# A change to a kernel

A Trainium2 kernel in raw Bass. Each change is traced through the code before it is run; then its result is given, and at the end why.

## The inputs

The reference program's inputs, by name, type and shape:

~~~text
x: float32 [4, 512, 512]
ctx_2048: float32 [4, 1601, 512]
L0_attn_Wi: float32 [512, 512]
L0_attn_Wf: float32 [512, 512]
L0_attn_Wg: float32 [512, 512]
L0_attn_Wo: float32 [512, 512]
L0_attn_gnorm_w: float32 [512]
L0_xattn_Wq: float32 [512, 512]
L0_xattn_Wk: float32 [512, 512]
L0_xattn_Wv: float32 [512, 512]
L0_ffn_w_ln1: float32 [512]
L0_ffn_wq: float32 [512, 512]
L0_ffn_bq: float32 [512]
L0_ffn_wk: float32 [512, 512]
L0_ffn_bk: float32 [512]
L0_ffn_wv: float32 [512, 512]
L0_ffn_bv: float32 [512]
L0_ffn_wo: float32 [512, 512]
L0_ffn_w_ln2: float32 [512]
L0_ffn_w_router: float32 [512, 8]
L0_ffn_w_gate_e: float32 [8, 512, 352]
L0_ffn_w_up_e: float32 [8, 512, 352]
L0_ffn_w_down_e: float32 [8, 352, 512]
L0_ffn_w_sh_gate: float32 [512, 1408]
L0_ffn_w_sh_up: float32 [512, 1408]
L0_ffn_w_sh_down: float32 [1408, 512]
L0_ffn_w_sh_eg: float32 [512, 1]
~~~

## The kernel

This version passes the check below. Parts that the changes do not touch are left out, as marked.

~~~python
from contextlib import ExitStack
import numpy as np
import concourse.bass as bass
from concourse import mybir
F32 = mybir.dt.float32
F32R = mybir.dt.float32r
BF16 = mybir.dt.bfloat16
ALU = mybir.AluOpType
ACT = mybir.ActivationFunctionType
AX_X = mybir.AxisListType.X
P = 128
B, T, H = 4, 512, 512
KC = H // P
# ... lines 14 to 17 left out
CT = -(-CTX // P)
# ... lines 19 to 23 left out
SH, SD = 16, 32
# ... lines 25 to 27 left out
class Count:
    def __init__(self, eng, sem, base=0):
        self.eng, self.sem, self.base, self.n = eng, sem, base, 0
    def done(self, ins):
        ins.then_inc(self.sem, 1)
        self.n += 1
        return self.n
    def wait(self, n=None):
        self.eng.wait_ge(self.sem, self.base + (self.n if n is None else n))
def apart(eng, sem, value, s_apart):
    eng.wait_ge(sem, value)
    eng.sem_inc(s_apart, 1)
# ... lines 40 to 50 left out
    def sem(self, *names):
        got = [self.nc.alloc_semaphore(self.tag + n) for n in names]
        self.sems += got
        return got if len(got) > 1 else got[0]
# ... lines 55 to 76 left out
def layernorm(dve, X, row, stats, mv, ve, rstd, own, s_ve, s_rstd, s_apart, it, tiles=TT):
    for t in range(tiles):
        own.done(dve.bn_stats(stats[:, t, :], one(X[:, bass.ds(row(t), 1), :])))
    apart(dve, own.sem, own.base + own.n, s_apart)
    for t in range(tiles):
        own.done(dve.bn_aggr(mv[:, t, :], stats[:, t, :]))
    own.wait()
    dve.tensor_scalar(ve[:], mv[:, :, 1], 1e-5, None, ALU.add).then_inc(s_ve, 1)
    dve.wait_ge(s_rstd, it + 1)
    for t in range(tiles):
        xt = one(X[:, bass.ds(row(t), 1), :])
        own.done(dve.tensor_scalar(xt, xt, mv[:, t, 0:1], rstd[:, t:t + 1], ALU.subtract, ALU.mult))
    own.wait()
def hgrn(nc, X, ident, d):
    with ExitStack() as stack:
# ... lines 92 to 117 left out
        s_apart = m.sem("apart")
# ... lines 119 to 150 left out
        def _(pool):
            pool.memset(half[:], -0.5).then_inc(s_const, 1)
            pool.wait_ge(s_const, 2)
            with pool.Fori(0, B) as b:
                own = Count(pool, s_pool, b * (KC - 1))
                for t in range(KC):
                    pool.wait_ge(s_o, b * KC + t + 1)
                    if t == 0:
                        pool.wait_ge(s_ss, b + 1)
                        pool.tensor_tensor(sumsq[:, 0, :], o[:, 0, :], o[:, 0, :], ALU.mult).then_inc(s_acc, 1)
                    else:
                        pool.wait_ge(s_acc, b * KC + t)
                        own.done(pool.tensor_tensor(osq[:], o[:, t % 2, :], o[:, t % 2, :], ALU.mult))
                        own.wait()
                        pool.tensor_tensor(sumsq[:, t % 2, :], sumsq[:, (t - 1) % 2, :], osq[:], ALU.add).then_inc(s_acc, 1)
# ... lines 166 to 196 left out
        def _(dve):
            dve.memset(ones[:], 1.0).then_inc(s_const, 1)
            dve.sem_inc(s_free, 2)
            dve.sem_inc(s_z, 1)
            dve.wait_ge(s_gw, 16)
            def split_lo(i):
                dve.wait_ge(s_whi, i + 1)
                dve.tensor_tensor(w_lo[i][:], w_raw[i % 2][:], w_hi[i][:], ALU.subtract).then_inc(s_wlo, 1)
            def x_split(b):
                dve.wait_ge(s_xhi, b + 1)
                dve.tensor_tensor(x_lo[:], x_raw[:], x_hi[:], ALU.subtract).then_inc(s_xlo, 1)
# ... lines 208 to 213 left out
            with dve.Fori(0, B) as b:
                own = Count(dve, s_dve, b * per)
                for t in range(KC):
# ... lines 217 to 219 left out
                    own.done(dve.tensor_tensor(v[:], gi[:], sig[:, q, 0, :], ALU.mult))
                    own.wait()
                    dve.wait_ge(s_sig, n * 4 + 3)
                    own.done(dve.tensor_tensor(v[:], v[:], sig[:, q, 2, :], ALU.mult))
                    own.wait()
                    if t >= 2:
                        dve.wait_ge(s_acc, n - 1)
                    dve.tensor_tensor_scan(o[:, q, :], sig[:, q, 1, :], v[:], 0.0, ALU.mult, ALU.add).then_inc(s_o, 1)
                    dve.wait_ge(s_sig, n * 4 + 4)
                    dve.tensor_tensor(sg[:], gg[:], sig[:, q, 3, :], ALU.mult).then_inc(s_free, 1)
                    dve.wait_ge(s_o, n + 1)
                    dve.wait_ge(s_free, n + 3)
                    dve.scalar_tensor_tensor(og[:, q, :], o[:, q, :], gw[:, t:t + 1], sg[:], ALU.mult, ALU.mult).then_inc(s_og, 1)
                    dve.wait_ge(s_ohi, n + 1)
                    dve.tensor_tensor(o_lo[:, t, :], og[:, q, :], o_hi[:, t, :], ALU.subtract).then_inc(s_olo, 1)
# ... lines 235 to 237 left out
                dve.tensor_scalar(ms[:], ss_bank[:, 0:TT], 1.0 / H, 1e-5, ALU.mult, ALU.add).then_inc(s_ms, 1)
                dve.wait_ge(s_r, b + 1)
                for t in range(TT):
                    xt = one(X[:, bass.ds(b * TT + t, 1), :])
                    dve.wait_ge(s_y, b * TT + t + 1)
                    dve.scalar_tensor_tensor(xt, y_bank[t], rr[:, t:t + 1], xt, ALU.mult, ALU.add).then_inc(s_z, 1)
                apart(dve, s_z, b * TT + TT + 1, s_apart)
                layernorm(dve, X, lambda t: b * TT + t, stats, mv, ve, rstd, own, s_ve, s_rstd, s_apart, b)
                assert own.n == per, own.n
        @block.tensor
        def _(pe):
            pe.sem_inc(s_ss, 1)
            pe.sem_inc(s_proj, 1)
            pe.wait_ge(s_const, 2)
            with pe.Fori(0, B) as b:
# ... lines 253 to 271 left out
                for t in range(TT):
                    ts = slice(t * P, (t + 1) * P)
                    last = product3(pe, y_bank[t][:], lambda c: o_hi[:, c, ts], lambda c: o_lo[:, c, ts],
# ... lines 275 to 277 left out
                pe.sem_inc(s_proj, 1)
def queries(nc, X, Qn, ident, d):
    with ExitStack() as stack:
# ... lines 281 to 293 left out
        s_apart = m.sem("apart")
# ... lines 295 to 312 left out
        def _(act):
            act.wait_ge(s_w, 16)
            act.activation(w_hi[:], w_raw[:], ACT.Copy).then_inc(s_whi, 1)
            with act.Fori(0, B) as b:
                apart(act, s_T, b * KC + KC, s_apart)
# ... lines 318 to 328 left out
        def _(dve):
            dve.sem_inc(s_qn, 2)
            dve.sem_inc(s_lo, KC)
            dve.sem_inc(s_ms, 2)
            dve.wait_ge(s_whi, 1)
            dve.tensor_tensor(w_lo[:], w_raw[:], w_hi[:], ALU.subtract).then_inc(s_wlo, 1)
            with dve.Fori(0, B) as b:
                own = Count(dve, s_dve, b * TT)
                for k in range(KC):
                    dve.wait_ge(s_hi, b * KC + k + 1)
                    dve.tensor_tensor(x_lo[:, k, :], bank[k][:], x_hi[:, k, :], ALU.subtract).then_inc(s_lo, 1)
                def normalise(t):
# ... lines 341 to 343 left out
                    dve.tensor_tensor(dst, src, rr[:, t % 2, :].unsqueeze(2).to_broadcast([P, XH, XD]), ALU.mult).then_inc(s_qn, 1)
                for t in range(TT):
                    dve.wait_ge(s_sq, b * TT + t + 1)
                    own.done(dve.tensor_reduce(red[:], sq[:, t % 2, :].rearrange("p (h e) -> p h e", e=XD), AX_X, ALU.add))
                    own.wait()
                    dve.tensor_scalar(ms[:, t % 2, :], red[:], 1.0 / XD, 1e-6, ALU.mult, ALU.add).then_inc(s_ms, 1)
# ... lines 350 to 354 left out
        def _(pe):
            pe.sem_inc(s_T, KC)
            pe.sem_inc(s_q, TT)
            pe.wait_ge(s_wlo, 1)
            with pe.Fori(0, B) as b:
# ... lines 360 to 366 left out
                for t in range(TT):
                    ts = slice(t * P, (t + 1) * P)
                    pe.wait_ge(s_qn, b * TT + t + 1)
                    product3(pe, bank[4 + t % 2][:], lambda c: x_hi[:, c, ts], lambda c: x_lo[:, c, ts],
                             lambda c: w_hi[:, c, :], lambda c: w_lo[:, c, :], KC).then_inc(s_q, 1)
def cross_attention(nc, X, Qn, ident, ident16, d):
    HW = HH * XD
    JOBS = TT + CT
    UNITS = 2 * CT
    with ExitStack() as stack:
# ... lines 377 to 397 left out
        on = m.sb("on", [P, TT, HG, XD])
# ... lines 399 to 404 left out
        s_apart = m.sem("apart")
# ... lines 406 to 414 left out
        s_ve, s_rstd, s_own, s_red = m.sem("ve", "rstd", "own", "red")
        block = stack.enter_context(nc.Block())
        n_slot = [(CT + 1) // 2, CT // 2]
        def nested(eng, body, after=None):
# ... lines 419 to 446 left out
        def _(sp):
# ... lines 448 to 451 left out
            weights(slice(0, 1), 0)
# ... lines 453 to 465 left out
        def _(pool):
            pool.memset(half[:], -0.5).then_inc(s_const, 1)
            pool.memset(half4[:], -0.5).then_inc(s_const, 1)
            pool.sem_inc(s_wlo, 1)
            pool.wait_ge(s_const, 2)
            def weights(n):
                for i in range(2):
                    ks = slice(i * KC // 2, (i + 1) * KC // 2)
# ... lines 474 to 476 left out
                    pool.tensor_tensor(w_lo[:, ks], w_raw[:], w_hi[:, ks], ALU.subtract).then_inc(s_wlo, 1)
# ... lines 478 to 491 left out
        def _(act):
            def body(b, hf, it):
# ... lines 494 to 519 left out
                for g in range(NG):
                    for u in range(UNITS):
                        lu = g * UNITS + u
                        kt, lt = u // 2, g * CT + u // 2
                        act.wait_ge(s_sc, it * NG * UNITS + lu + 1)
# ... lines 525 to 529 left out
        def _(dve):
# ... lines 531 to 535 left out
            dve.sem_inc(s_oc, 1)
            dve.sem_inc(s_lo, 1)
            dve.sem_inc(s_xo, 1)
            def body(b, hf, it):
                own = Count(dve, s_own, it * 2 * NG + b * 3 * TT)
                for s in range(STEPS + 1):
                    for n, j in tiles(s, SPLIT):
# ... lines 543 to 545 left out
                        dve.tensor_tensor(c_lo[:, n % 2], c_raw[n % 2], c_hi[:, n % 2], ALU.subtract).then_inc(s_lo, 1)
# ... lines 547 to 550 left out
                    for n, j in tiles(s, NORM):
# ... lines 552 to 555 left out
                        dve.tensor_tensor(kn[:, j % 2, :].rearrange("p (h e) -> p h e", e=XD),
                                          kv_bank[n % 4][:, 0:HW].rearrange("p (h e) -> p h e", e=XD),
                                          rr[:, n % 3, :].unsqueeze(2).to_broadcast([P, HH, XD]), ALU.mult).then_inc(s_kn, 1)
                    for j in jobs(s, HIGH):
# ... lines 560 to 565 left out
                        dve.tensor_tensor(rest[:, j % 2, :].rearrange("p (h e) -> p h e", e=XD), source(j, b, hf), h0, ALU.subtract).then_inc(s_R, 1)
                    for j in jobs(s, MID):
# ... lines 568 to 570 left out
                        dve.tensor_tensor(slots(parts, "L", j)[:, :, 0, :], rest[:, j % 2, :].rearrange("p (h e) -> p h e", e=XD), m0, ALU.subtract).then_inc(s_L, 1)
                    for n, j in tiles(s, SQUARE):
                        dve.wait_ge(s_sq, it * CT + n + 1)
                        dve.tensor_reduce(red[:], sq[:].rearrange("p (h e) -> p h e", e=XD), AX_X, ALU.add).then_inc(s_red, 1)
# ... lines 575 to 577 left out
                        dve.tensor_scalar(ms[:, n % 3, :], red[:], 1.0 / XD, 1e-6, ALU.mult, ALU.add).then_inc(s_ms, 1)
                        dve.wait_ge(s_ms, it * CT + n + 1)
                for g in range(NG):
# ... lines 581 to 585 left out
                    own.done(dve.reciprocal(rec[:].rearrange("p (t g) -> p t g", t=TT), ot[:, :, :, XD]))
                    own.wait()
                    own.done(dve.tensor_tensor(on[:].rearrange("p t g e -> p (t g) e"), ot_bank[:].rearrange("p (q e) -> p q e", e=32)[:, :, 0:XD],
                                               rec[:].unsqueeze(2).to_broadcast([P, TT * HG, XD]), ALU.mult))
                    own.wait()
                    xo = X[:, bass.ds(b * TT, TT), bass.ds(hf * HW + g * HG * XD, HG * XD)]
                    dve.tensor_tensor(xo, xo, on[:].rearrange("p t g e -> p t (g e)"), ALU.add).then_inc(s_xo, 1)
                    dve.wait_ge(s_xo, gi + 2)
            def after(b):
                own = Count(dve, s_own, (b * 2 + 2) * 2 * NG + b * 3 * TT)
                layernorm(dve, X, lambda t: b * TT + t, stats, mv, ve, rstd, own, s_ve, s_rstd, s_apart, b)
            nested(dve, body, after)
        @block.tensor
        def _(pe):
            pe.sem_inc(s_pv, 1)
            pe.wait_ge(s_ones, 4)
            def body(b, hf, it):
# ... lines 603 to 623 left out
                def scores(g, u):
                    lu = g * UNITS + u
                    if lu >= 3:
                        pe.wait_ge(s_ex, it * NG * UNITS + lu - 2)
                    for j in range(2):
                        h = g * HG + 2 * (u % 2) + j
                        mm = pe.matmul(score_banks[lu % 3][:, j, :], kT[:, h, (u // 2) * P:(u // 2 + 1) * P], qT[:, h, :], start=True, stop=True)
                    mm.then_inc(s_sc, 1)
                def turn(g):
                    gi = it * NG + g
                    pe.wait_ge(s_oc, gi + 2)
                    pe.wait_ge(s_xo, gi + 1)
                    for t in range(TT):
                        tr = pe.transpose(ot_bank[:, t * P:(t + 1) * P], oT[:, t * P:(t + 1) * P], ident[:])
                    tr.then_inc(s_ot, 1)
                for u in range(3):
                    scores(0, u)
                for lt in range(NG * CT):
                    g, kt = divmod(lt, CT)
                    for u in (2 * lt + 3, 2 * lt + 4):
                        if u < NG * UNITS:
                            scores(*divmod(u, UNITS))
                    pe.wait_ge(s_ex, it * NG * UNITS + 2 * lt + 2)
                    if kt == 0:
                        pe.wait_ge(s_oc, it * NG + g + 1)
                    for j in range(HG):
                        mm = pe.matmul(o_bank[32 * j:32 * j + XD + 1, :], vx[:, kt, g * HG + j, :], prob[:, lt % 2, j, :],
                                       start=kt == 0, stop=kt == CT - 1)
                    mm.then_inc(s_pv, 1)
                    if kt == 2 and g:
                        turn(g - 1)
                turn(NG - 1)
            nested(pe, body)
def self_attention(nc, X, x0, ident, ident16, d):
    HPC = P // SD
    PER = 2 * TT
    UNITS = KC * PER
    SCALE = SD ** -0.5
    BLOCKS = TT * (TT + 1) // 2
    with ExitStack() as stack:
        m = Memory(nc, stack, "s_")
        names = ["wq", "wk", "wv", "wo"]
        w_hi = [m.sb(f"w_hi{i}", [P, KC, H], F32R) for i in range(4)]
        w_lo = [m.sb(f"w_lo{i}", [P, KC, H], F32R) for i in range(4)]
        w1 = m.sb("w1", [P, KC])
        bqk = m.sb("bqk", [P, 2, KC])
        bv = m.sb("bv", [P, H])
        cos = m.sb("cos", [P, T])
        sin = m.sb("sin", [P, T])
        h_hi = m.sb("h_hi", [P, KC, T], F32R)
        h_lo = m.sb("h_lo", [P, KC, T], F32R)
        v = m.sb("v", [P, TT, H])
        qk = m.sb("qk", [P, T])
        turned = m.sb("turned", [P, T])
        tcos = m.sb("tcos", [P, T])
        rot = m.sb("rot", [P, 2, T])
        q_hi = m.sb("q_hi", [P, 2, T], F32R)
        q_lo = m.sb("q_lo", [P, 2, T], F32R)
        k_hi = m.sb("k_hi", [P, HPC, T], F32R)
        k_lo = m.sb("k_lo", [P, HPC, T], F32R)
        p = m.sb("p", [P, 2, 2, T])
        junk = m.sb("junk", [P, H], BF16)
        pT = m.sb("pT", [P, HPC, BLOCKS * P])
        xs = pT[:, 0:2, :].rearrange("p a n -> p (a n)")[:, 0:TT * H].rearrange("p (t n) -> p t n", t=TT)
        w_raw = pT[:, 2:4, :].rearrange("p a n -> p (a n)")[:, 0:KC * H].rearrange("p (k n) -> p k n", k=KC)
        a_hi = m.sb("a_hi", [P, KC, T], F32R)
        a_lo = m.sb("a_lo", [P, KC, T], F32R)
        neg = m.sb("neg", [P, P], BF16)
        half = m.sb("half", [P, TT])
        ss = m.sb("ss", [P, TT])
        ms = m.sb("ms", [P, TT])
        rr = m.sb("rr", [P, TT])
        top = m.sb("top", [P, 2])
        bias = m.sb("bias", [P, 2, 2])
        rs = m.sb("rs", [P, 2, 2])
        rc = m.sb("rc", [P, 2])
        psum, bank = m.banks()
        s_apart = m.sem("apart")
        sc_banks = [psum[:, 2 * i:2 * i + 2, :] for i in range(2)]
        tr_banks, o_bank, qk_bank = psum[:, 4:6, :], bank[6], bank[7]
        h_bank, out_bank, v_bank = bank[0:4], bank[4:6], bank[6:8]
        s_const, s_zero, s_ld, s_saved = m.sem("const", "zero", "ld", "saved")
# ... lines 706 to 712 stand in the diff
        block = stack.enter_context(nc.Block())
        DUE = {0: [(0, 2)], 1: [(0, 3)], 2: [(1, "project q")], 3: [(1, "project k")], 5: [(1, "q"), (1, 0)], 6: [(1, 1)]}
        FIRST = ("project q", "project k", "q", 0, 1, 2, 3)
        NEXT_SQUARES, NEXT_MEAN = UNITS - 6, UNITS - 4
        def chunk_events(n):
            c, r = divmod(n, PER)
            return [(c + dc, what) for dc, what in DUE.get(r, []) if c + dc < KC and (c or dc)]
        def unit(n):
            return n // PER, n // TT % 2, n % TT
        def batches(eng, batch):
            with eng.Fori(0, B - 1) as b:
                batch(b, False)
            batch(B - 1, True)
        @block.sync
        def _(sp):
            for dst, src in ((w1, "w1"), (bqk, "bqk"), (bv, "bv"), (cos, "cos"), (sin, "sin")):
                sp.dma_start(dst[:], d[src]).then_inc(s_ld, 16)
            for i in range(4):
                dst = w_raw if i % 2 else xs
                if i >= 2:
                    sp.wait_ge(s_wlo, i - 1)
                sp.dma_start(dst, d[names[i]].rearrange("(k p) n -> p k n", p=P)).then_inc(s_w[i], 16)
            sp.dma_start(x0.rearrange("p (t n) -> p t n", t=B * TT), X[:]).then_inc(s_saved, 16)
        @block.gpsimd
        def _(pool):
            pool.memset(half[:], -0.5).then_inc(s_const, 1)
            pool.memset(neg[:], 0.0).then_inc(s_const, 1)
# ... lines 740 to 755 stand in the diff
        @block.scalar
        def _(act):
            for i in range(4):
                act.wait_ge(s_w[i], 16)
                act.activation(w_hi[i][:], w_raw if i % 2 else xs, ACT.Copy).then_inc(s_whi, 1)
            act.wait_ge(s_ld, 80)
            act.wait_ge(s_wlo, 4)
            act.wait_ge(s_zero, 2)
            def squares(b):
                for t in range(TT):
                    act.activation(junk[:], one(X[:, bass.ds(b * TT + t, 1), :]), ACT.Square, accum_out=ss[:, t:t + 1]).then_inc(s_ss, 1)
                    act.wait_ge(s_ss, b * TT + t + 1)
            def normalise(b):
                apart(act, s_r, b + 1, s_apart)
                for t in range(TT):
                    act.activation(xs[:, t, :], one(X[:, bass.ds(b * TT + t, 1), :]), ACT.Copy, scale=rr[:, t:t + 1]).then_inc(s_xs, 1)
                for k in range(KC):
                    act.wait_ge(s_T, b * KC + k + 1)
                    act.activation(h_hi[:, k, :], h_bank[k], ACT.Copy, scale=w1[:, k:k + 1]).then_inc(s_hhi, 1)
            squares(0)
            normalise(0)
            def batch(b, last):
                def event(c, what):
                    if what in ("project q", "project k"):
                        i = what == "project k"
                        n = b * 2 * KC + 2 * c + i
                        act.wait_ge(s_qk, n + 1)
                        act.wait_ge(s_rot, n + 1)
                        act.activation(qk[:], qk_bank, ACT.Identity, bias=bqk[:, int(i), c:c + 1]).then_inc(s_qb, 1)
                    elif what == "q":
                        act.wait_ge(s_rot, b * 2 * KC + 2 * c + 2)
                        act.activation(q_hi[:, c % 2, :], rot[:, 0, :], ACT.Copy).then_inc(s_qhi, 1)
                    else:
                        r = slice(32 * what, 32 * what + 32)
                        act.wait_ge(s_rot, b * 2 * KC + 2 * c + 3)
                        if c:
                            act.wait_ge(s_sc, b * UNITS + (c - 1) * PER + (what // 2 + 1) * TT)
                        act.activation(k_hi[r, what, :], rot[r, 1, :], ACT.Copy).then_inc(s_khi, 1)
                for e in FIRST:
                    event(0, e)
                for n in range(UNITS + 3):
                    if 0 <= (u := n - 2) < UNITS:
                        c, j, t = unit(u)
                        act.wait_ge(s_tr, b * UNITS + u + 1)
                        if j == 0 and t == 0 and c:
                            act.wait_ge(s_o, b * KC + c)
                        at = t * (t + 1) // 2 * P
                        L = (t + 1) * P
                        act.activation(pT[:, 2 * j:2 * j + 2, at:at + L], tr_banks[:, :, 0:L], ACT.Copy).then_inc(s_ev, 1)
                    if n < UNITS:
                        L = (n % TT + 1) * P
                        act.wait_ge(s_nb, b * UNITS + n + 1)
                        if n >= 2:
                            act.wait_ge(s_tr, b * UNITS + n - 1)
                        for j in range(2):
                            act.activation(p[:, n % 2, j, 0:L], sc_banks[n % 2][:, j, 0:L], ACT.Exp, bias=bias[:, n % 2, j:j + 1],
                                           scale=SCALE, accum_out=rs[:, n % 2, j:j + 1]).then_inc(s_ex, 1)
                        for e in chunk_events(n):
                            event(*e)
                        if n == NEXT_SQUARES:
                            if not last:
                                squares(b + 1)
                    if 0 <= n - 3 < UNITS and (n - 3) % PER == PER - 1:
                        c = (n - 3) // PER
                        act.wait_ge(s_o, b * KC + c + 1)
                        act.activation(a_hi[:, c, :], o_bank, ACT.Copy).then_inc(s_ahi, 1)
                if not last:
                    normalise(b + 1)
            batches(act, batch)
        @block.vector
# ... lines 826 to 832 stand in the diff
                dve.tensor_tensor(w_lo[i][:], w_raw if i % 2 else xs, w_hi[i][:], ALU.subtract).then_inc(s_wlo, 1)
            dve.wait_ge(s_ld, 80)
            dve.wait_ge(s_zero, 2)
            dve.wait_ge(s_saved, 16)
            def mean(b):
                dve.wait_ge(s_ss, b * TT + TT)
                dve.tensor_scalar(ms[:], ss[:], 1.0 / H, 1e-6, ALU.mult, ALU.add).then_inc(s_ms, 1)
            def low_parts(b):
                for k in range(KC):
                    dve.wait_ge(s_hhi, b * KC + k + 1)
                    dve.scalar_tensor_tensor(h_lo[:, k, :], h_bank[k], w1[:, k:k + 1], h_hi[:, k, :], ALU.mult, ALU.subtract).then_inc(s_hlo, 1)
# ... lines 844 to 879 stand in the diff
                        g = b * UNITS + n
                        dve.wait_ge(s_sc, g + 1)
                        dve.reduce_max(top[:], sc_banks[n % 2][:, :, 0:L], AX_X).then_inc(s_top, 1)
                        dve.wait_ge(s_top, g + 1)
                        if n >= 2:
                            dve.wait_ge(s_ex, 2 * (g - 1))
                        dve.tensor_scalar(bias[:, n % 2, :], top[:], -SCALE, None, ALU.mult).then_inc(s_nb, 1)
                        dve.wait_ge(s_nb, g + 1)
                    if 0 <= (u := n - 1) < UNITS:
                        L = (u % TT + 1) * P
                        g = b * UNITS + u
                        dve.wait_ge(s_ex, 2 * (g + 1))
                        dve.reciprocal(rc[:], rs[:, u % 2, :]).then_inc(s_rc, 1)
                        dve.wait_ge(s_rc, g + 1)
                        pu = p[:, u % 2, :, 0:L]
# ... lines 895 to 902 stand in the diff
                    if 0 <= n - 3 < UNITS and (n - 3) % PER == PER - 1:
                        c = (n - 3) // PER
                        dve.wait_ge(s_ahi, b * KC + c + 1)
                        dve.tensor_tensor(a_lo[:, c, :], o_bank, a_hi[:, c, :], ALU.subtract).then_inc(s_alo, 1)
                def residual(t):
                    xt = one(X[:, bass.ds(b * TT + t, 1), :])
                    dve.wait_ge(s_y, b * TT + t + 1)
                    dve.tensor_tensor(xt, xt, out_bank[t % 2], ALU.add).then_inc(s_x, 1)
                residual(0)
                residual(1)
                if not last:
                    low_parts(b + 1)
                residual(2)
                residual(3)
            batches(dve, batch)
        @block.tensor
        def _(pe):
            pe.wait_ge(s_const, 3)
            pe.wait_ge(s_wlo, 4)
            def turn(b):
                for k in range(KC):
                    for t in range(TT):
                        pe.wait_ge(s_xs, b * TT + t + 1)
                        tr = pe.transpose(h_bank[k][:, t * P:(t + 1) * P], xs[:, t, k * P:(k + 1) * P], ident[:])
                    tr.then_inc(s_T, 1)
            turn(0)
            def batch(b, last):
                pe.wait_ge(s_hlo, b * KC + KC)
                h = (lambda c: h_hi[:, c, :], lambda c: h_lo[:, c, :])
                for t in range(TT):
                    ts = slice(t * P, (t + 1) * P)
                    if t >= 2:
                        pe.wait_ge(s_vs, b * TT + t - 1)
                    product3(pe, v_bank[t % 2], lambda c: h_hi[:, c, ts], lambda c: h_lo[:, c, ts],
                             lambda c: w_hi[2][:, c, :], lambda c: w_lo[2][:, c, :], KC).then_inc(s_v, 1)
                pe.wait_ge(s_vs, b * TT + TT)
                pe.wait_ge(s_x, b * TT + 1)
                def project(c, i):
                    fs = slice(c * P, (c + 1) * P)
                    if c or i:
                        pe.wait_ge(s_qb, b * 2 * KC + 2 * c + i)
                    product3(pe, qk_bank, lambda k: w_hi[i][:, k, fs], lambda k: w_lo[i][:, k, fs], *h, KC).then_inc(s_qk, 1)
                def weighted(c):
                    pe.wait_ge(s_ev, b * UNITS + (c + 1) * PER)
                    if c:
                        pe.wait_ge(s_alo, b * KC + c)
                    for t in range(TT):
                        at = t * (t + 1) // 2
                        for kt in range(t + 1):
                            for j in range(HPC):
                                hd = c * HPC + j
                                mm = pe.matmul(o_bank[32 * j:32 * j + 32, t * P:(t + 1) * P], v[:, kt, hd * SD:(hd + 1) * SD],
                                               pT[:, j, (at + kt) * P:(at + kt + 1) * P], start=kt == 0, stop=kt == t)
                    mm.then_inc(s_o, 1)
                project(0, 0)
                project(0, 1)
                for n in range(UNITS + 2):
                    if n < UNITS:
                        c, pair, t = unit(n)
                        L = (t + 1) * P
                        ts = slice(t * P, L)
                        if pair == 0 and t == 0:
                            pe.wait_ge(s_qlo, b * KC + c + 1)
                        if t == 0:
                            pe.wait_ge(s_klo, (b * KC + c) * HPC + 2 * pair + 2)
                        if n >= 2:
                            pe.wait_ge(s_ex, 2 * (b * UNITS + n - 1))
                        for i in range(2):
                            j = 2 * pair + i
                            out = sc_banks[n % 2][:, i, 0:L]
                            pe.matmul(out, q_hi[:, c % 2, ts], k_hi[:, j, 0:L], start=True, stop=False)
                            pe.matmul(out, q_hi[:, c % 2, ts], k_lo[:, j, 0:L], start=False, stop=False)
                            pe.matmul(sc_banks[n % 2][:, i, ts], ident16[:], neg[:], start=False, stop=False, skip_group_check=True)
                            mm = pe.matmul(out, q_lo[:, c % 2, ts], k_hi[:, j, 0:L], start=False, stop=True)
                        mm.then_inc(s_sc, 1)
                        for c, what in chunk_events(n):
                            if what in ("project q", "project k"):
                                project(c, int(what == "project k"))
                    if 0 <= (u := n - 2) < UNITS:
                        pe.wait_ge(s_pn, b * UNITS + u + 1)
                        if u >= 1:
                            pe.wait_ge(s_ev, b * UNITS + u)
                        for i in range(2):
                            for kt in range(u % TT + 1):
                                ks = slice(kt * P, (kt + 1) * P)
                                tr = pe.transpose(tr_banks[:, i, ks], p[:, u % 2, i, ks], ident[:])
                        tr.then_inc(s_tr, 1)
                    if 0 <= (u := n - 3) < UNITS and u % PER == PER - 1:
# ... lines 991 to 993 left out
                for t in range(TT):
                    ts = slice(t * P, (t + 1) * P)
                    if t >= 2:
                        pe.wait_ge(s_x, b * TT + t)
                    product3(pe, out_bank[t % 2], lambda c: a_hi[:, c, ts], lambda c: a_lo[:, c, ts],
# ... lines 999 to 1003 left out
def moe(nc, X, x0, ident, d, out):
    GU, DN = KC * MI, len(IT) * H
    NR = NEXP + 1
    with ExitStack() as stack:
# ... lines 1008 to 1043 left out
        s_apart = m.sem("apart")
# ... lines 1045 to 1049 left out
        s_lg, s_lc, s_own, s_ex, s_mid, s_sg = m.sem("lg", "lc", "own", "ex", "mid", "sg")
# ... lines 1051 to 1053 left out
        s_in, s_add = m.sem("in", "add")
# ... lines 1055 to 1075 left out
        def _(pool):
            pool.memset(half[:], -0.5).then_inc(s_const, 1)
            pool.wait_ge(s_const, 1)
            pool.sem_inc(s_add, 1)
            with pool.Fori(0, B) as b:
# ... lines 1081 to 1084 left out
                pool.tensor_tensor(X[:, bass.ds(b * TT, TT), :], X[:, bass.ds(b * TT, TT), :], x_in, ALU.add).then_inc(s_add, 1)
# ... lines 1086 to 1089 left out
        def _(act):
            act.wait_ge(s_ld, 32)
            act.activation(wr_hi[:], wr, ACT.Copy).then_inc(s_wrhi, 1)
            with act.Fori(0, B) as b:
                apart(act, s_T, b * KC + KC, s_apart)
                for t in range(TT):
                    act.activation(xs[:, t, :], one(X[:, bass.ds(b * TT + t, 1), :]), ACT.Square, accum_out=ss[:, t:t + 1]).then_inc(s_ss, 1)
                apart(act, s_r, b + 1, s_apart)
# ... lines 1098 to 1139 left out
        def _(dve):
            dve.sem_inc(s_uplo, 1)
            dve.sem_inc(s_dnlo, 1)
            dve.sem_inc(s_t1, 1)
            dve.sem_inc(s_a, 2)
            dve.sem_inc(s_x, TT)
            dve.sem_inc(s_hlo, KC)
            dve.wait_ge(s_wrhi, 1)
            dve.tensor_tensor(wr_lo[:], wr, wr_hi[:], ALU.subtract).then_inc(s_wr, 1)
            with dve.Fori(0, B) as b:
                dve.wait_ge(s_ss, b * TT + TT)
                dve.tensor_scalar(ms[:], ss[:], 1.0 / H, 1e-6, ALU.mult, ALU.add).then_inc(s_ms, 1)
                for k in range(KC):
                    dve.wait_ge(s_hhi, b * KC + k + 1)
                    dve.scalar_tensor_tensor(h_lo[:, k, bass.ds(b * T, T)], h_bank[k], w2[:, k:k + 1], h_hi[:, k, bass.ds(b * T, T)], ALU.mult, ALU.subtract).then_inc(s_hlo, 1)
# ... lines 1155 to 1158 left out
            own = Count(dve, s_own)
            dve.wait_ge(s_lc, 2 * B)
            own.done(dve.tensor_reduce(small[:], logit[:, :, 0:NEXP], AX_X, ALU.max))
            own.wait()
            dve.tensor_tensor(prob[:], logit[:, :, 0:NEXP], small[:].unsqueeze(2).to_broadcast([P, NTILE, NEXP]), ALU.subtract).then_inc(s_mid, 1)
            dve.wait_ge(s_ex, 1)
            own.done(dve.tensor_reduce(small[:], prob[:], AX_X, ALU.add))
            own.wait()
            own.done(dve.reciprocal(small[:], small[:]))
            own.wait()
            own.done(dve.tensor_tensor(prob[:], prob[:], small[:].unsqueeze(2).to_broadcast([P, NTILE, NEXP]), ALU.mult))
            own.wait()
            own.done(dve.memset(rank[:], 0.0))
            own.wait()
            for j in range(NEXP):
                pj = prob[:, :, j:j + 1]
                if j:
                    own.done(dve.tensor_tensor(above[:, :, 0:j], pj.to_broadcast([P, NTILE, j]), prob[:, :, 0:j], ALU.is_gt))
                if j + 1 < NEXP:
                    own.done(dve.tensor_tensor(above[:, :, j + 1:NEXP], pj.to_broadcast([P, NTILE, NEXP - j - 1]), prob[:, :, j + 1:NEXP], ALU.is_ge))
                own.wait()
                if j:
                    own.done(dve.tensor_tensor(rank[:, :, 0:j], rank[:, :, 0:j], above[:, :, 0:j], ALU.add))
                if j + 1 < NEXP:
                    own.done(dve.tensor_tensor(rank[:, :, j + 1:NEXP], rank[:, :, j + 1:NEXP], above[:, :, j + 1:NEXP], ALU.add))
                own.wait()
            own.done(dve.tensor_scalar(above[:], rank[:], 2.0, None, ALU.is_lt))
            own.wait()
            dve.tensor_tensor(comb[:, :, 0:NEXP], prob[:], above[:], ALU.mult).then_inc(s_route, 1)
            dve.wait_ge(s_route, 1)
            dve.wait_ge(s_sg, NE - NEXP)
            def split_up(e, par):
                dve.wait_ge(s_uphi, e + 1)
                dve.tensor_tensor(up_lo[:, par], up_raw[:], up_hi[:, par], ALU.subtract).then_inc(s_uplo, 1)
            def split_down(e):
                dve.wait_ge(s_dnhi, e + 1)
                dve.tensor_tensor(dn_lo[:], dn_raw[:], dn_hi[:], ALU.subtract).then_inc(s_dnlo, 1)
# ... lines 1196 to 1198 left out
            with dve.Fori(0, NE // 2) as pair:
                for par in range(2):
                    e = pair * 2 + par
                    def down(g):
                        for t in range(TT):
# ... lines 1204 to 1206 left out
                            dve.scalar_tensor_tensor(X[:, q, :], y_bank[t], weight, X[:, q, :], ALU.mult, ALU.add).then_inc(s_x, 1)
                    for g in range(B):
                        for i, (r0, rows) in enumerate(IT):
# ... lines 1210 to 1212 left out
                            dve.tensor_tensor(act_f[0:rows, :], gate[0:rows, :], sig[0:rows, :], ALU.mult).then_inc(s_t1, 1)
                            dve.wait_ge(s_t1, n + 2)
                            dve.wait_ge(s_gu, n * 2 + 2)
                            dve.tensor_tensor(act_f[0:rows, :], act_f[0:rows, :], up[0:rows, :], ALU.mult).then_inc(s_a, 1)
                            dve.wait_ge(s_ahi, n + 1)
                            dve.tensor_tensor(a_lo[0:rows, g % 2, i, :], act_f[0:rows, :], a_hi[0:rows, g % 2, i, :], ALU.subtract).then_inc(s_alo, 1)
                            if par and g == B - 1 and i == NI - 1:
                                apart(dve, s_alo, n + 1, s_apart)
# ... lines 1221 to 1235 left out
            with dve.Fori(0, B) as b:
                own = Count(dve, s_own2, b * 3 * TT)
                layernorm(dve, X, lambda t: b * TT + t, stats, mv, ve, rstd, own, s_ve, s_rstd, s_apart, b)
                dve.sem_inc(s_fin, 1)
        @block.tensor
        def _(pe):
            pe.sem_inc(s_T, KC)
            pe.sem_inc(s_y, 1)
# ... lines 1244 to 1259 left out
            with pe.Fori(0, NE // 2) as pair:
                for par in range(2):
                    e = pair * 2 + par
                    def down(g):
                        pe.wait_ge(s_alo, e * B * NI + (g + 1) * NI)
                        pe.wait_ge(s_dnlo, e + 2)
                        for t in range(TT):
                            ts = slice(t * P, (t + 1) * P)
                            pe.wait_ge(s_x, e * B * TT + g * TT + t + 1)
                            k = 0
                            for i, (r0, rows) in enumerate(IT):
                                for a, w in ((a_hi, dn_hi), (a_hi, dn_lo), (a_lo, dn_hi)):
                                    mm = pe.matmul(y_bank[t], a[0:rows, g % 2, i, ts], w[0:rows, i, :], start=k == 0, stop=k == 3 * NI - 1)
# ... lines 1273 to 1275 left out
                    for g in range(B):
                        gs = slice(g * T, (g + 1) * T)
# ... lines 1278 to 1312 left out
def lay_out(i):
# ... lines 1314 to 1334 left out
    a["cos"], a["sin"] = rotary()
# ... lines 1336 to 1344 left out
def rotary():
    f = np.float32
    inv = f(1) / np.power(f(1000000.0), np.arange(0, SD, 2, dtype=f) / f(SD))
    angle = np.arange(T, dtype=f)[None, :] * inv[:, None]
    cos, sin = np.cos(angle), np.sin(angle)
    return (np.tile(np.concatenate([cos, cos], 0), (P // SD, 1)).astype(f),
            np.tile(np.concatenate([-sin, sin], 0), (P // SD, 1)).astype(f))
# ... lines 1352 to 1361 left out
~~~

## The check

Each version is built for the chip and then run in the instruction-level simulator with its race detector on. The run must end, and the outputs must be finite and agree with the reference within bounds. A version can fail by a data race, a semaphore race, a deadlock, NaN or inf, wrong values, a read of memory that it has not written, or a refusal by the build. The simulator fills memory that was never written with NaN and refuses most reads of bytes that still belong to an earlier tile.

## Change 1, to the kernel above

~~~diff
--- before.py
+++ after.py
@@ -706,7 +706,7 @@
         s_w = m.sem(*[f"w{i}" for i in range(4)])
         s_whi, s_wlo = m.sem("whi", "wlo")
         s_ss, s_ms, s_r, s_xs, s_T, s_hhi, s_hlo = m.sem("ss", "ms", "r", "xs", "T", "hhi", "hlo")
-        s_v, s_vs, s_qk, s_qb, s_tc, s_rot, s_own = m.sem("v", "vs", "qk", "qb", "tc", "rot", "own")
+        s_v, s_vs, s_qk, s_qb, s_tc, s_rot, s_turned, s_ts = m.sem("v", "vs", "qk", "qb", "tc", "rot", "turned", "ts")
         s_qhi, s_qlo, s_khi, s_klo = m.sem("qhi", "qlo", "khi", "klo")
         s_sc, s_nb, s_ex, s_pn, s_tr, s_ev, s_top, s_rc = m.sem("sc", "nb", "ex", "pn", "tr", "ev", "top", "rc")
         s_o, s_ahi, s_alo, s_y, s_x = m.sem("o", "ahi", "alo", "y", "x")
@@ -740,16 +740,49 @@
             pool.wait_ge(s_const, 2)
             pool.affine_select(out=neg[:], in_=neg[:], compare_op=ALU.is_ge, fill=-1e30, base=0,
                                pattern=[[-1, P]], channel_multiplier=1).then_inc(s_const, 1)
+            pool.sem_inc(s_rot, 1)
             pool.wait_ge(s_ld, 80)
             def inverse_root(b):
                 pool.wait_ge(s_ms, b + 1)
                 pool.tensor_tensor(rr[:], ms[:], half[:], ALU.pow).then_inc(s_r, 1)
             inverse_root(0)
             def batch(b, last):
-                for i in range(2 * KC):
-                    pool.wait_ge(s_qb, b * 2 * KC + i + 1)
-                    pool.wait_ge(s_rot, b * 2 * KC + i + 1)
-                    pool.tensor_tensor(tcos[:], qk[:], cos[:], ALU.mult).then_inc(s_tc, 1)
+                def event(c, what):
+                    if what in ("project q", "project k"):
+                        i = int(what == "project k")
+                        n = b * 2 * KC + 2 * c + i
+                        pool.wait_ge(s_qb, n + 1)
+                        pool.wait_ge(s_rot, n + 1)
+                        if c and i == 0:
+                            pool.wait_ge(s_klo, (b * KC + c) * HPC)
+                        pool.tensor_tensor(tcos[:], qk[:], cos[:], ALU.mult).then_inc(s_tc, 1)
+                        pool.wait_ge(s_turned, n + 1)
+                        pool.tensor_tensor(turned[:], turned[:], sin[:], ALU.mult).then_inc(s_ts, 1)
+                        pool.wait_ge(s_tc, n + 1)
+                        pool.wait_ge(s_ts, n + 1)
+                        if c:
+                            if i == 0:
+                                pool.wait_ge(s_qlo, b * KC + c)
+                            else:
+                                pool.wait_ge(s_klo, (b * KC + c) * HPC)
+                        pool.tensor_tensor(rot[:, i, :], tcos[:], turned[:], ALU.add).then_inc(s_rot, 1)
+                    elif what == "q":
+                        pool.wait_ge(s_qhi, b * KC + c + 1)
+                        pool.tensor_tensor(q_lo[:, c % 2, :], rot[:, 0, :], q_hi[:, c % 2, :], ALU.subtract).then_inc(s_qlo, 1)
+                    else:
+                        r = slice(32 * what, 32 * what + 32)
+                        pool.wait_ge(s_khi, (b * KC + c) * HPC + what + 1)
+                        if what:
+                            pool.wait_ge(s_klo, (b * KC + c) * HPC + what)
+                        else:
+                            pool.wait_ge(s_qlo, b * KC + c + 1)
+                        pool.tensor_tensor(k_lo[r, what, :], rot[r, 1, :], k_hi[r, what, :], ALU.subtract).then_inc(s_klo, 1)
+                for e in FIRST:
+                    event(0, e)
+                for n in range(UNITS):
+                    for e in chunk_events(n):
+                        event(*e)
+                pool.wait_ge(s_klo, (b + 1) * KC * HPC)
                 if not last:
                     inverse_root(b + 1)
             batches(pool, batch)
@@ -826,7 +859,6 @@
         def _(dve):
             dve.memset(k_hi[:].bitcast(F32), 0.0).then_inc(s_zero, 1)
             dve.memset(k_lo[:].bitcast(F32), 0.0).then_inc(s_zero, 1)
-            dve.sem_inc(s_rot, 1)
             dve.sem_inc(s_x, 1)
             for i in range(4):
                 dve.wait_ge(s_whi, i + 1)
@@ -844,36 +876,16 @@
             mean(0)
             low_parts(0)
             def batch(b, last):
-                own = Count(dve, s_own, b * 4 * KC)
                 for t in range(TT):
                     dve.wait_ge(s_v, b * TT + t + 1)
                     dve.tensor_tensor(v[:, t, :], v_bank[t % 2], bv[:], ALU.add).then_inc(s_vs, 1)
-                def event(c, what):
-                    if what in ("project q", "project k"):
-                        i = int(what == "project k")
-                        n = b * 2 * KC + 2 * c + i
-                        apart(dve, s_qb, n + 1, s_apart)
-                        own.done(dve.stream_shuffle(turned[:], qk[:], [(r + SD // 2) % SD for r in range(SD)]))
-                        own.wait()
-                        own.done(dve.tensor_tensor(turned[:], turned[:], sin[:], ALU.mult))
-                        own.wait()
-                        dve.wait_ge(s_tc, n + 1)
-                        if c:
-                            if i == 0:
-                                dve.wait_ge(s_qlo, b * KC + c)
-                            else:
-                                dve.wait_ge(s_klo, (b * KC + c) * HPC)
-                        dve.tensor_tensor(rot[:, i, :], tcos[:], turned[:], ALU.add).then_inc(s_rot, 1)
-                        dve.wait_ge(s_rot, n + 2)
-                    elif what == "q":
-                        dve.wait_ge(s_qhi, b * KC + c + 1)
-                        dve.tensor_tensor(q_lo[:, c % 2, :], rot[:, 0, :], q_hi[:, c % 2, :], ALU.subtract).then_inc(s_qlo, 1)
-                    else:
-                        r = slice(32 * what, 32 * what + 32)
-                        dve.wait_ge(s_khi, (b * KC + c) * HPC + what + 1)
-                        dve.tensor_tensor(k_lo[r, what, :], rot[r, 1, :], k_hi[r, what, :], ALU.subtract).then_inc(s_klo, 1)
-                for e in FIRST:
-                    event(0, e)
+                def shuffle(c, what):
+                    n = b * 2 * KC + 2 * c + int(what == "project k")
+                    dve.wait_ge(s_rot, n + 1)
+                    apart(dve, s_qb, n + 1, s_apart)
+                    dve.stream_shuffle(turned[:], qk[:], [(r + SD // 2) % SD for r in range(SD)]).then_inc(s_turned, 1)
+                for e in ("project q", "project k"):
+                    shuffle(0, e)
                 for n in range(UNITS + 4):
                     if n < UNITS:
                         L = (n % TT + 1) * P
@@ -895,8 +907,9 @@
                         dve.tensor_tensor(pu, pu, rc[:].unsqueeze(2).to_broadcast([P, 2, L]), ALU.mult).then_inc(s_pn, 1)
                         dve.wait_ge(s_pn, g + 1)
                     if n < UNITS:
-                        for e in chunk_events(n):
-                            event(*e)
+                        for c, what in chunk_events(n - 1) if n else []:
+                            if what in ("project q", "project k"):
+                                shuffle(c, what)
                         if n == NEXT_MEAN:
                             if not last:
                                 mean(b + 1)
~~~

### Trace

**Step 1. The hunks.**
- Semaphores of `self_attention`: `s_own` goes, and `s_turned` and `s_ts` arrive.
- GpSimd: the seed `sem_inc(s_rot, 1)` arrives. The batch body becomes the full event list: `tcos`, `turned` times `sin`, `rot`, `q_lo`, `k_lo`. A closing wait on `s_klo` is added.
- VectorE start: the seed of `s_rot` goes.
- VectorE batch: `own` and `event` go. `shuffle` stays, writing `turned` from `qk`, and is called twice before the unit loop.
- VectorE unit loop: `shuffle` runs for `chunk_events(n - 1)`, one unit later than before.

**Step 2. Names and legality.** The only printed uses of `s_own` in this function were `Count(dve, s_own, ...)` and its `own.done`/`own.wait` lines, and all of them leave. Lines 991 to 993 and 999 to 1003 are not printed, but they stand in the PE body. The semaphore count rises by one.

GpSimd operands are `qk`, `cos`, `sin`, `tcos`, `turned`, `rot`, `q_hi`, `q_lo`, `k_hi`, `k_lo`. All come from `m.sb`, so the Trainium skill's PSUM page, which bars GpSimd from PSUM, is respected. `k_lo[r, what, :]` covers 32 partitions from 0, 32, 64 or 96, the same on every operand, with dim 0 stepping one row. F32R output of a GpSimd subtract is a form `cross_attention` appears to use for `w_lo` (its allocation is left out); the Trainium skill states no rule about it.

**Step 3. The seed of `s_rot`.** Act and `shuffle` wait for `n + 1` before event n. GpSimd adds 1 first, so after n rotations the value is n + 1. Could the seed and a completion be confused? GpSimd itself waits `s_rot >= n + 1` before each `tcos`, so for n = 0 the seed has landed before any rotation is issued. All increments come from one engine, each observed before the next.

**Step 4. One projection, n = 0, then n = 1.** Act writes `qk` and raises `s_qb` to 1. VectorE waits `s_rot >= 1` and `s_qb >= 1`, shuffles, and raises `s_turned` to 1. GpSimd multiplies `tcos`, waits `s_turned >= 1`, multiplies `turned` in place, then waits `s_tc >= 1` and `s_ts >= 1`. Both products are therefore complete before the add, which matters because consecutive GpSimd instructions are no barrier. `s_rot` becomes 2.

For n = 1, Act waits `s_rot >= 2` before rewriting `qk`. That value implies the shuffle and `tcos` have read the old bytes. `shuffle` waits 2 before overwriting `turned`, which the add has then read. `tcos` is rewritten after the same wait. `sin` and `cos` are covered by `s_ld >= 80`, five loads of 16.

**Step 5. Reuse of `rot`.** At c = 1 the q rotation (n = 2) waits `s_qlo >= 1`, and the k rotation waits `s_klo >= 4`. Does that also cover Act's reads? `q_lo` waits on `s_qhi` and each `k_lo` on its `s_khi`, so Act's copies precede. At b = 1, c = 0 there is no such branch, but the previous batch ended with `s_klo >= 16`, and each chunk's what = 0 waited on `s_qlo`. The new reuse is ordered.

**Step 6. `k_lo` and `q_lo` against the zero fill and the PE.** VectorE fills `k_lo` with zeros, and GpSimd never waits on `s_zero`. Is the fill ordered with GpSimd's write? GpSimd waits on `s_khi`, and Act waited `s_zero >= 2` before any `k_hi`. That chain closes it; the PE, waiting on `s_klo`, inherits it.

For reuse at c = 1, what = 0, Act waits `s_sc >= b*32 + 4` before `k_hi`, so pair 0 of chunk 0 has been read. For what = 2 it waits 8. At c = 0 of the next batch, Act has already passed `s_tr` for unit 31, which follows that unit's `s_pn` and `s_sc`. For `q_lo[:, 0]` at c = 2, Act's q copy comes at n = 13 after `s_nb >= 14`, which follows `s_sc >= 14`; chunk 0 is finished. `s_qhi` carries that to GpSimd.

**Step 7. Semaphore order within GpSimd.** `s_klo` for what = 1..3 waits for the previous value, and what = 0 waits for `s_qlo`. The last of a chunk is awaited at the next `project q`. DUE places (c,2) and (c,3) at r = 0 and 1 and `project q` of c + 1 at r = 2, so `s_klo >= (b*KC + c)*HPC` lies behind GpSimd's own earlier work. `s_tc` and `s_ts` are each awaited before their next increment.

**Step 8. Deadlock at first, middle and last trips.** FIRST: VectorE's second shuffle waits `s_rot >= 2`, which needs only the first shuffle and Act. Act's second bias copy waits the same. No circle.

Chunk 1: PE issues `project(1, 0)` at n = 2, and Act raises `s_qb` to 3 after the exponentials of unit 2. VectorE shuffles at n = 3 after raising `s_nb` for unit 3, so Act can proceed; the lag of one unit puts the shuffle behind nothing Act needs for that copy. Act's `project k` at n = 3 needs `s_rot >= 4`, hence the n = 3 shuffle, whose own waits are `s_qb >= 3` and `s_rot >= 3`. PE's `project(1, 1)` needs `s_qb >= 3`. PE unit 8 needs `s_qlo >= 2` and `s_klo >= 6`, from Act's events at n = 5 and 6; unit 12 needs 8, from n = 8 and 9.

Last chunk: its k projection comes at r = 3 of chunk 2, n = 19, and is shuffled at n = 20. Units 24 and 25 supply the last two `k_lo`. No event is lost to the shift, since n - 1 still covers every project event below unit 31.

**Step 9. Batch turn.** GpSimd waits `s_klo >= (b+1)*16`, then `s_ms >= b + 2`, which VectorE gives at n = 28. VectorE waits for no GpSimd event there beyond rotations already done. Rewriting `rr` follows `s_ms`, then `s_ss`, then Act's earlier `normalise`, whose reads come before those squares on Act.

**Step 10. Waits lost from VectorE.** The removed `s_qlo`, `s_khi` and `s_tc` waits guarded writes that moved too; `shuffle` has its own `s_rot` wait. VectorE's remaining buffers (among them `top`, `bias`, `rc`, `p`, `v`, `h_lo`) have their own waits. PE's reuse of bank 7 for `v_bank` still follows Act's last `qk_bank` read: `s_klo` implies a GpSimd add that waited on `s_qb`.

**Step 11. Weighing.** No race, stall or unwritten read was found. The riskiest new access is the GpSimd write of `k_lo` over VectorE's zeros and the PE's reads, closed by `pool.wait_ge(s_khi, (b * KC + c) * HPC + what + 1)`. What remains is a builder rule or a detector that sees less through chained waits. The forecast is a pass.

Verdict before the run: it passes the check (chance of passing: 88 in 100).

### Result

The version passed the check.

## Why change 1 passed

A near version failed with a data race:

~~~text
RaceCondition: Serialization hazard (Pool instruction with Q7 core 2 reading SBUF partitions 32-47 then Pool instruction with Q7 core 0 reading SBUF partitions 32-47): the earlier instruction is Pool instruction #224 and engine Pool is only synchronized with Pool instructions through #223 when the current instruction issues; two Q7 cores both reading, or both writing, the same 16 SBUF partitions at the same time can corrupt data and hang the Pool engine (seen on trn2 hardware). Make the Pool engine wait for the earlier instruction's completion before it issues the current one.
Earlier instruction:
[cut]
~~~

From that version to this one:

~~~diff
--- before.py
+++ after.py
@@ -754,4 +754,6 @@
                         pool.wait_ge(s_qb, n + 1)
                         pool.wait_ge(s_rot, n + 1)
+                        if c and i == 0:
+                            pool.wait_ge(s_klo, (b * KC + c) * HPC)
                         pool.tensor_tensor(tcos[:], qk[:], cos[:], ALU.mult).then_inc(s_tc, 1)
                         pool.wait_ge(s_turned, n + 1)
@@ -771,4 +773,8 @@
                         r = slice(32 * what, 32 * what + 32)
                         pool.wait_ge(s_khi, (b * KC + c) * HPC + what + 1)
+                        if what:
+                            pool.wait_ge(s_klo, (b * KC + c) * HPC + what)
+                        else:
+                            pool.wait_ge(s_qlo, b * KC + c + 1)
                         pool.tensor_tensor(k_lo[r, what, :], rot[r, 1, :], k_hi[r, what, :], ALU.subtract).then_inc(s_klo, 1)
                 for e in FIRST:
@@ -777,4 +783,5 @@
                     for e in chunk_events(n):
                         event(*e)
+                pool.wait_ge(s_klo, (b + 1) * KC * HPC)
                 if not last:
                     inverse_root(b + 1)
~~~

The message supplies the rule: two Q7 cores reading the same 16 partitions at once can corrupt data and hang the Pool engine. Cores are counted from the operand's start partition. The full-height `q_lo` subtract starts at 0, so core 2 reads partitions 32-47. The what = 1 subtract reads `rot[r, 1, :]` and `k_hi[r, 1, :]`, which start at 32, so core 0 reads those same partitions.

The source lines are cut from the message, but in the changed Pool code only the what = 1 subtract starts at 32, and `q_lo` is the only full-height instruction that its wait leaves open, so #224 is `q_lo`. In the near version the `k_lo` subtracts waited only for `s_khi`. That comes from Act, and shows `rot` complete but not `q_lo`.

A line that orders the pair is `pool.wait_ge(s_qlo, b * KC + c + 1)` at what = 0, which stands before the what = 1 issue.

Of the other three added waits, the one under `if what:` orders each `k_lo` slice after the one before. Two cover the opposite direction, from a `k_lo` slice to a full-height instruction starting at 0. `pool.wait_ge(s_klo, (b * KC + c) * HPC)` stands before the next chunk's `tcos`. `pool.wait_ge(s_klo, (b + 1) * KC * HPC)` stands before `inverse_root` and the next batch. Their absence alone was not run.

In the kernel before the change these subtracts ran on VectorE, so no Q7 core took part. The simulator pass settles nothing about the chip.

The trace in hindsight. The forecast was right, but the Q7 partition-sharing risk was never raised. Step 7 names the deciding waits, `s_qlo` at what = 0 among them, only as semaphore order; step 4 treats Q7 order only for data dependence.

One step is false. Step 7: "The last of a chunk is awaited at the next `project q`" holds for chunks 0 to 2. The next batch's c = 0 has no such wait; chunk 3 is covered by the closing `s_klo` wait, 16 for b = 0, as step 5 says.

Step 2 left the F32R output on GpSimd without a rule; the build accepted it. Step 11's doubt about the detector and chained waits is settled for this simulator run.

To carry over. When work on partition slices moves to GpSimd beside full-height instructions, map each operand's partitions to Q7 cores from its start.
